# Moving the routing gap arithmetic and the running class counts of the steady batches from the Vector engine to the Pool engine

A Trainium2 kernel in raw Bass, reviewed for correctness before it was run.

## The reference

~~~python
import numpy as np
import jax
import jax.numpy as jnp
def _softmax(x, axis=-1):
    return jax.nn.softmax(x, axis=axis)
def _gelu(x):
    return jax.nn.gelu(x, approximate=True)
def _silu(x):
    return jax.nn.silu(x)
def _sigmoid(x):
    return jax.nn.sigmoid(x)
def _layernorm(x, axis=-1, eps=1e-05):
    m = jnp.mean(x, axis=axis, keepdims=True)
    v = jnp.var(x, axis=axis, keepdims=True)
    return (x - m) / jnp.sqrt(v + eps)
def _scatter_add(tgt, idx, src, axis=0):
    return tgt.at[idx].add(src)
def _segment_sum(src, seg, n):
    return jax.ops.segment_sum(src, seg, n)
kernel_name = 'mk_metaformer_d1_conv_nhwc256_r4_10b186'
def setup_inputs(seed: int=0):
    np.random.seed(seed)
    _w = jnp.asarray
    def _rec_inputs():
        import jax
        import jax.numpy as jnp
        _gk = jax.random.key(seed)
        x = -0.000125 + 0.9999 * jax.random.normal(jax.random.fold_in(_gk, 1), (32, 16, 16, 64), jnp.float32)
        return x
    x = _rec_inputs()
    def _L0_conv_setup():
        import jax, jax.numpy as jnp
        import numpy as np
        from jax import lax
        HEADS, DK, DV, WSZ = (8, 32, 32, 8)
        SCALE = DK ** (-0.5)
        def _conv(t, w):
            return lax.conv_general_dilated(t, w, (1, 1), 'SAME', dimension_numbers=('NHWC', 'HWIO', 'NHWC'))
        key = jax.random.key(seed)
        ks = jax.random.split(key, 8)
        B, H, W, C = (32, 16, 16, 64)
        s1 = 1.0 / np.sqrt(C)
        s3 = 1.0 / np.sqrt(9 * C)
        return {'x': jax.random.normal(ks[0], (B, H, W, C), jnp.float32), 'w_q': jax.random.normal(ks[1], (1, 1, C, DK * HEADS), jnp.float32) * s1, 'w_k': jax.random.normal(ks[2], (1, 1, C, DK * HEADS), jnp.float32) * s1, 'w_v': jax.random.normal(ks[3], (1, 1, C, DV * HEADS), jnp.float32) * s1, 'w_local': jax.random.normal(ks[4], (3, 3, DV * HEADS, DV * HEADS), jnp.float32) * s3, 'b_local': jnp.zeros((DV * HEADS,), jnp.float32), 'w_out': jax.random.normal(ks[5], (1, 1, DV * HEADS, C), jnp.float32) * s1, 'b_out': jnp.zeros((C,), jnp.float32)}
    _L0_conv_all = _L0_conv_setup()
    _L0_conv_in = {k: v for k, v in _L0_conv_all.items() if k in ('w_q', 'w_k', 'w_v', 'w_local', 'b_local', 'w_out', 'b_out')}
    del _L0_conv_all
    def _L0_ffn_setup():
        import jax, jax.numpy as jnp
        import numpy as np
        TOP_K = 2
        key = jax.random.key(seed)
        ks = jax.random.split(key, 4)
        B, L, D, H, E = (8, 1024, 64, 256, 8)
        s = 0.02
        return {'x': jax.random.normal(ks[0], (B, L, D), jnp.float32), 'Wg': jax.random.normal(ks[1], (D, E), jnp.float32) * s, 'bg': jnp.zeros((E,), jnp.float32), 'W1': jax.random.normal(ks[2], (E, D, H), jnp.float32) * s, 'b1': jnp.zeros((E, H), jnp.float32), 'W2': jax.random.normal(ks[3], (E, H, D), jnp.float32) * s, 'b2': jnp.zeros((E, D), jnp.float32)}
    _L0_ffn_all = _L0_ffn_setup()
    _L0_ffn_in = {k: v for k, v in _L0_ffn_all.items() if k in ('Wg', 'bg', 'W1', 'b1', 'W2', 'b2')}
    del _L0_ffn_all
    return {'x': x, 'L0_conv_w_q': _L0_conv_in['w_q'], 'L0_conv_w_k': _L0_conv_in['w_k'], 'L0_conv_w_v': _L0_conv_in['w_v'], 'L0_conv_w_local': _L0_conv_in['w_local'], 'L0_conv_b_local': _L0_conv_in['b_local'], 'L0_conv_w_out': _L0_conv_in['w_out'], 'L0_conv_b_out': _L0_conv_in['b_out'], 'L0_ffn_Wg': _L0_ffn_in['Wg'], 'L0_ffn_bg': _L0_ffn_in['bg'], 'L0_ffn_W1': _L0_ffn_in['W1'], 'L0_ffn_b1': _L0_ffn_in['b1'], 'L0_ffn_W2': _L0_ffn_in['W2'], 'L0_ffn_b2': _L0_ffn_in['b2']}
def reference(x, L0_conv_w_q, L0_conv_w_k, L0_conv_w_v, L0_conv_w_local, L0_conv_b_local, L0_conv_w_out, L0_conv_b_out, L0_ffn_Wg, L0_ffn_bg, L0_ffn_W1, L0_ffn_b1, L0_ffn_W2, L0_ffn_b2):
    import jax
    import jax.numpy as jnp
    def _L0_conv_ref(x, w_q, w_k, w_v, w_local, b_local, w_out, b_out):
        import jax, jax.numpy as jnp
        import numpy as np
        from jax import lax
        HEADS, DK, DV, WSZ = (8, 32, 32, 8)
        SCALE = DK ** (-0.5)
        def _conv(t, w):
            return lax.conv_general_dilated(t, w, (1, 1), 'SAME', dimension_numbers=('NHWC', 'HWIO', 'NHWC'))
        B, H, W, C = x.shape
        nx, ny = (H // WSZ, W // WSZ)
        q = _conv(x, w_q)
        k = _conv(x, w_k)
        v = _conv(x, w_v)
        local_out = _conv(v, w_local) + b_local
        def to_windows(t, d):
            t = t.reshape(B, nx, WSZ, ny, WSZ, HEADS, d)
            return t.transpose(0, 1, 3, 5, 2, 4, 6).reshape(B * nx * ny, HEADS, WSZ * WSZ, d)
        qw, kw, vw = (to_windows(q, DK), to_windows(k, DK), to_windows(v, DV))
        dots = jnp.einsum('bhid,bhjd->bhij', qw, kw) * SCALE
        attn = jax.nn.softmax(dots, axis=-1)
        out = jnp.einsum('bhij,bhjd->bhid', attn, vw)
        out = out.reshape(B, nx, ny, HEADS, WSZ, WSZ, DV)
        out = out.transpose(0, 1, 4, 2, 5, 3, 6).reshape(B, H, W, HEADS * DV)
        out = out + local_out
        out = _conv(out, w_out) + b_out
        return out
    def _L0_ffn_ref(x, Wg, bg, W1, b1, W2, b2):
        import jax, jax.numpy as jnp
        import numpy as np
        TOP_K = 2
        B, L, D = x.shape
        E = W1.shape[0]
        xf = x.reshape(-1, D)
        gate_logits = xf @ Wg + bg
        top_w, top_i = jax.lax.top_k(gate_logits, TOP_K)
        top_w = jax.nn.softmax(top_w, axis=-1)
        w_dense = jnp.sum(jax.nn.one_hot(top_i, E, dtype=xf.dtype) * top_w[..., None], axis=1)
        out = jnp.zeros_like(xf)
        for e in range(E):
            h = jax.nn.gelu(xf @ W1[e] + b1[e], approximate=False)
            out = out + w_dense[:, e:e + 1] * (h @ W2[e] + b2[e])
        return out.reshape(B, L, D)
    def _gn(v, G=32, eps=1e-05):
        B_, H_, W_, C_ = v.shape
        g = v.reshape(B_, H_, W_, G, C_ // G)
        m = jnp.mean(g, axis=(1, 2, 4), keepdims=True)
        s = jnp.var(g, axis=(1, 2, 4), keepdims=True)
        return ((g - m) / jnp.sqrt(s + eps)).reshape(v.shape)
    def _ln_c(v, eps=1e-06):
        m = jnp.mean(v, axis=-1, keepdims=True)
        s = jnp.var(v, axis=-1, keepdims=True)
        return (v - m) / jnp.sqrt(s + eps)
    def _ln_t(v, eps=1e-05):
        m = jnp.mean(v, axis=-1, keepdims=True)
        s = jnp.var(v, axis=-1, keepdims=True)
        return (v - m) / jnp.sqrt(s + eps)
    def _to_tokens(v):
        B_, H_, W_, C_ = v.shape
        return v.reshape(B_, H_ * W_, C_)
    def _from_tokens(t, like):
        return t.reshape(like.shape)
    x = x + _L0_conv_ref(_ln_c(x), L0_conv_w_q, L0_conv_w_k, L0_conv_w_v, L0_conv_w_local, L0_conv_b_local, L0_conv_w_out, L0_conv_b_out)
    t = _to_tokens(x)
    t = t + _L0_ffn_ref(_ln_t(t), L0_ffn_Wg, L0_ffn_bg, L0_ffn_W1, L0_ffn_b1, L0_ffn_W2, L0_ffn_b2)
    x = _from_tokens(t, x)
    return x
_drawn_inputs = setup_inputs
def setup_inputs(seed=0):
    import zlib
    import numpy as np
    out = dict(_drawn_inputs(seed))
    spreads = {'L0_conv_b_local': (0.0, 0.1),
     'L0_conv_b_out': (0.0, 0.34),
     'L0_ffn_bg': (0.0, 0.654),
     'L0_ffn_b1': (0.0, 0.8),
     'L0_ffn_b2': (0.0, 0.492)}
    factors = {'L0_ffn_Wg': 3.725, 'L0_ffn_W1': 8.0, 'L0_ffn_W2': 8.0}
    for name, (base, spread) in spreads.items():
        noise = np.random.default_rng([zlib.crc32(name.encode()), seed]).standard_normal(out[name].shape)
        drawn = base * np.exp(spread * noise) if base else spread * noise
        out[name] = jnp.asarray(drawn.astype(out[name].dtype))
    for name, factor in factors.items():
        out[name] = (out[name] * factor).astype(out[name].dtype)
    return out
~~~

## The kernel before

This version passed the check below.

Parts that the change does not touch are left out, as marked.

~~~python
import itertools
import numpy as np
import concourse.bass as bass
from concourse import mybir
from contextlib import ExitStack
F32 = mybir.dt.float32
F16 = mybir.dt.float16
U32 = mybir.dt.uint32
ACT = mybir.ActivationFunctionType
ALU = mybir.AluOpType
AX = mybir.AxisListType
B, HI, WI, C = 32, 16, 16, 64
HEADS, DK, WSZ = 8, 32, 8
HC = HEADS * DK
E, HID = 8, 256
P = 128
WT = WSZ * WSZ
NT = B * HI * WI // P
TG = 4
NG = NT // TG
GT = TG * P
IG = GT // (HI * WI)
PAIRS = HEADS // 2
TAPS = 9
PADW = WI + 4
PADH = HI + 2
KH = HID // P
BT = 2 * TG
CLS = E * (E - 1) // 2
CAP = NT * P
DYN = NT - 1
BLOCKS = CLS + DYN
NOROW = NT * P
ROW = 2 * C + 4
# ... lines 35 to 37 left out
REC = R_B2 + C // 2
SLOTS = 22
REACH = 6
LANES = 16
GANG = 4
EPS_C, EPS_T = 1e-6, 1e-5
SCALE = DK ** -0.5
XS = 16.0
WS = 16.0
# ... lines 47 to 53 left out
    return g == s
def tile(g, u):
    return sh(g, u // TG), u % TG
def idx(g, per, extra=0):
    return at(g, per, extra)
def wait(eng, sem, value):
    if value > 0:
        eng.wait_ge(sem, value)
def steps(body, first, last):
    for s in range(first, last + 1):
        body(s)
TP = (TAPS + 1) // 2
QT = NT // 4
LOADS = (0, QT // 2, QT, 2 * QT, 3 * QT, NT)
LAST = NG + 3
BATCH = [(2 * b, 2) for b in range(NG // 2)]
NB = len(BATCH)
LATE = NG // 2 - 3
SHARED = NG // 2 - 2
def stats_slot(b):
    return 4 * (BATCH[b][0] + BATCH[b][1] + 1) + 2
STEADY = dict(norm=(1, 2, 3), halves=(4, 5, 6, 7), low=(6, 8), turned=9, xs=10, gate=11, gate_out=11, logits=11, top=(12, 12),
              index=(13, 13), classes=(13, 14), tanh=15, ranks=15, ranks_out=15, weights=16, place=17,
              send=(18, 19, 20, 21, 22, 23, 24, 25))
PLANS = {b: STEADY for b in range(3)}
PLANS[3] = dict(STEADY, send=(18, 19, 20, 20, 21, 21, 22, 22))
PLANS[4] = dict(STEADY, top=(12, 12), index=(12, 12), classes=(13, 13), tanh=14, ranks=14, ranks_out=14, weights=15, place=15,
                send=(16, 16, 17, 17, 18, 18, 18, 18))
PLANS[5] = dict(norm=(2, 2, 3), halves=(4, 4, 5, 5), low=(5, 6), turned=7, xs=7, gate=8, gate_out=8, logits=9, top=(10, 10),
                index=(10, 10), classes=(10, 10), tanh=12, ranks=12, ranks_out=12, weights=13, place=13, send=(18,) * 8)
PLANS[6] = dict(norm=(1, 4), power=2, halves=(6, 6, 7, 7), low=(7, 8), turned=9, xs=9, gate=10, gate_out=10, logits=10, top=(11, 11),
                index=(11, 11), classes=(11, 11), tanh=11, ranks=11, ranks_out=11, weights=12, place=12, send=(13,) * 8)
PLANS[7] = dict(norm=(0, 1), power=1, halves=(2, 2, 3, 3), low=(3, 3), turned=4, xs=5, gate=5, gate_out=5, logits=5, top=(6, 6),
                index=(6, 6), classes=(6, 6), tanh=7, ranks=7, ranks_out=7, weights=7, place=7, send=(8,) * 8)
def parts(b, step, g, u):
    slots = PLANS[b].get(step, ())
    return [k for k, slot in enumerate(slots if isinstance(slots, tuple) else (slots,)) if stats_slot(b) + slot == 4 * g + u]
def due(step, g, u):
    return [(b, k) for b in range(NB) for k in parts(b, step, g, u)]
EARLY = 5
FIRST = TG * (BATCH[EARLY][0] + BATCH[EARLY][1]) - CLS
REST = DYN - FIRST
HEAD = 7
TABLE = FIRST + 5
def full_of(j):
    if j < FIRST:
        return j
    return j - CLS if j >= FIRST + CLS else None
def block_of(d):
    return d if d < FIRST else d + CLS
PAIR_OF = list(itertools.combinations(range(E), 2))
def groups(b):
    return range(BATCH[b][0], BATCH[b][0] + BATCH[b][1])
def tiles_of(b):
    return range(TG * BATCH[b][0], TG * (BATCH[b][0] + BATCH[b][1]))
def program(nc, x, w_qk, w_vh, w_v, w_local, b_local, w_out, b_out, wg, bg, w1, b2, w2b1, cst, cst16, rows_hbm, out):
    ctx = ExitStack()
    with ctx:
        def sb(name, shape, dt=F32):
            return ctx.enter_context(nc.sbuf_tensor(name, shape, dt))
        def sem(name):
            return ctx.enter_context(nc.semaphore(name))
# ... lines 116 to 220 left out
        RING = len(wcur)
        SENT_FROM = RING - 10
        banks = [ctx.enter_context(nc.psum_tensor(f"bank{i}", [P, 512], F32)) for i in range(8)]
# ... lines 224 to 281 left out
        x1_ready = sem("x1_ready")
        half_ready = sem("half_ready")
        xn_ready = sem("xn_ready")
        stats1_ready = sem("stats1_ready")
        rstd_ready = sem("rstd_ready")
        xw_ready = sem("xw_ready")
        stats2_ready = sem("stats2_ready")
        ln2_step = sem("ln2_step")
        ln2_ready = sem("ln2_ready")
        high2_ready = sem("high2_ready")
        half2_ready = sem("half2_ready")
        norm2_ready = sem("norm2_ready")
        xt2_done = sem("xt2_done")
        xs2_ready = sem("xs2_ready")
        gate_done = sem("gate_done")
        lg_ready = sem("lg_ready")
        route_step = sem("route_step")
        gap_ready = sem("gap_ready")
        tanh_ready = sem("tanh_ready")
        weights_ready = sem("weights_ready")
        class_ready = sem("class_ready")
        rank_done = sem("rank_done")
        rank_ready = sem("rank_ready")
        pos_ready = sem("pos_ready")
        sent = [sem("sent_early"), sem("sent_late")]
        rows_set = sem("rows_set")
        filled = sem("filled")
        last_ready = sem("last_ready")
        tb_ready = sem("tb_ready")
        power_in = sem("power_in")
        power_out = sem("power_out")
        masked = sem("masked")
        gate_out_ready = sem("gate_out_ready")
        tb_done = sem("tb_done")
        table_ready = sem("table_ready")
        row_in = [sem(f"row_in{i}") for i in range(SLOTS)]
        xt3_done = sem("xt3_done")
# ... lines 319 to 334 left out
        def rt_bank(b):
            return turn[XT] if b < LATE else turn[XSWAP]
        def gate_words(b):
            return rt_bank(b)[:, 0:TG * BATCH[b][1] * 2 * E]
        def rank_words(b):
            return turn[X16][:, 2 * P:2 * P + (TG * BATCH[b][1] + 1) * CLS]
        hidb = [[banks[0], banks[1]], [banks[5], banks[6]]]
        xtb = [banks[2], banks[3]]
# ... lines 343 to 358 left out
        def _(sp):
# ... lines 360 to 367 left out
            for k in range(2):
                sp.dma_start(rows[2:3, k * C:(k + 1) * C], b_out.unsqueeze(0)).then_inc(rows_in, 16)
            for k in range(2):
                sp.dma_start(wloc[:, k], w_local.rearrange("a b i o -> i (a b) o")[k * P:(k + 1) * P]).then_inc(wloc_in, 16)
            for k in range(2, len(LOADS) - 1):
                load_x(k)
            sp.dma_start(bg_sb[:], bg.unsqueeze(0).broadcast_to([P, E])).then_inc(ffn_in, 16)
            for h in range(2):
                sp.dma_start(wg_sb[h * C:(h + 1) * C, :], wg).then_inc(ffn_in, 16)
# ... lines 377 to 382 left out
            sp.wait_ge(rows_set, 4)
            sp.dma_start(rows_hbm.rearrange("(k n) r -> n k r", n=CAP)[0:P], zrow[:].unsqueeze(1).broadcast_to([P, CLS + 1, ROW])).then_inc(filled, 16)
            for j in range(BLOCKS):
                d, k = full_of(j), j - FIRST
# ... lines 387 to 405 left out
        def _(pool):
            nc.gpsimd.memset(ident[:], 0.0).then_inc(pool_step, 1)
            nc.gpsimd.memset(ones32[:], 1.0).then_inc(ident_ready, 1)
            pool.wait_ge(pool_step, 1)
            nc.gpsimd.affine_select(out=ident[:], in_=ident[:], compare_op=ALU.not_equal, fill=1.0, base=0,
                                    pattern=[[-1, P]], channel_multiplier=1).then_inc(ident_ready, 1)
            pool.wait_ge(ident_ready, 2)
            nc.gpsimd.tensor_copy(ident16[:], ident[:]).then_inc(ident_ready, 1)
            for w in range(2):
                pool.wait_ge(ident_ready, 3 + w)
                nc.gpsimd.tensor_copy(sel16[:, w].rearrange("p (k a c) -> p k a c", k=2, c=WSZ),
                                      ident16[:].rearrange("p (a n c) -> p a n c", n=2, c=WSZ)[:, :, w].unsqueeze(1)
                                      .broadcast_to([P, 2, WSZ, WSZ])).then_inc(ident_ready, 1)
            for k in range(2):
                rows_k = slice(k * C, (k + 1) * C)
                pool.wait_ge(ident_ready, 5 + k)
                nc.gpsimd.tensor_copy(both16[rows_k], ident16[rows_k, rows_k].unsqueeze(1).broadcast_to([C, 2, C])).then_inc(ident_ready, 1)
            pool.wait_ge(ident_ready, 7)
            nc.gpsimd.memset(xsp[:], 0.0).then_inc(zeroed, 1)
            nc.gpsimd.memset(half_pow[:], -0.5).then_inc(rows_set, 1)
# ... lines 426 to 428 left out
            def before_normalise(g, u):
                if u == 1:
                    wait(pool, norm_ready, at(g, 1, 0))
                    if is_step(g, 2):
                        pool.wait_ge(rstd_ready, 2)
                    if is_step(g, 4):
                        pool.wait_ge(rstd_ready, 3)
                if u == 2:
                    wait(pool, half_ready, at(g, 2, 1))
                    wait(pool, x16_done, at(g, 1, -1))
                    wait(pool, xswap_done, at(g, 1, -1))
            def normalise(g, u):
                b = g % 2
                def of_tile(a):
                    return a[:, bass.ds(idx(g, TG), TG)].unsqueeze(2).broadcast_to([P, TG, C])
                if u == 1:
                    nc.gpsimd.tensor_tensor(xc[:, b], x_sb[:, bass.ds(idx(g, TG), TG), :], of_tile(mean), ALU.subtract).then_inc(half_ready, 1)
                if u == 2:
                    nc.gpsimd.tensor_tensor(xn[:, b], xc[:, b], of_tile(rstd), ALU.mult).then_inc(xn_ready, 1)
                    nc.gpsimd.tensor_tensor(hl[:, b, :, 0, :], xc[:, b], of_tile(rstd), ALU.mult).then_inc(half_ready, 1)
                if u == 3:
                    wait(pool, xn_ready, at(g, 1, 0))
                    wait(pool, half_ready, at(g, 2, 2))
                    nc.gpsimd.tensor_tensor(hl[:, b, :, 1, :], xn[:, b], hl[:, b, :, 0, :], ALU.subtract).then_inc(norm_ready, 1)
            pool_n = [0]
            def link(ins):
                pool_n[0] += 1
                ins.then_inc(ln2_step, 1)
            def linked():
                pool.wait_ge(ln2_step, pool_n[0])
            def token_norm(b, part):
                n = TG * BATCH[b][1]
# ... lines 461 to 463 left out
                if part == 0:
                    wait(pool, stats2_ready, groups(b)[-1] + 1)
                    if b == 0:
                        pool.wait_ge(rows_set, 4)
                    link(nc.gpsimd.tensor_tensor(a, me, mo, ALU.subtract))
                    link(nc.gpsimd.tensor_tensor(v, qe, qo, ALU.add))
                    link(nc.gpsimd.tensor_tensor(m, me, mo, ALU.add))
                    linked()
                    link(nc.gpsimd.tensor_tensor(a, a, a, ALU.mult))
                    linked()
                    link(nc.gpsimd.tensor_scalar(a, a, C / 4.0, C * EPS_T, ALU.mult, ALU.add))
                if part == 1:
                    linked()
                    link(nc.gpsimd.tensor_tensor(v, v, a, ALU.add))
                    linked()
                    link(nc.gpsimd.tensor_tensor(r, v, half_pow[:, 0:n], ALU.pow))
                    linked()
                    link(nc.gpsimd.tensor_tensor(a, r, r, ALU.mult))
                    linked()
                    link(nc.gpsimd.tensor_tensor(a, a, v, ALU.mult))
                if part == 2:
                    linked()
                    link(nc.gpsimd.tensor_scalar(a, a, -0.5 * XS * C ** 0.5, 1.5 * XS * C ** 0.5, ALU.mult, ALU.add))
                    link(nc.gpsimd.tensor_scalar(m, m, -0.5, 0.0, ALU.mult, ALU.add))
                    linked()
                    link(nc.gpsimd.tensor_tensor(rstd[:, lo:hi], r, a, ALU.mult))
                    linked()
                    nc.gpsimd.tensor_tensor(nm[:, lo:hi], m, rstd[:, lo:hi], ALU.mult).then_inc(ln2_ready, 1)
            def power(b):
                n = TG * BATCH[b][1]
                pool.wait_ge(power_in, b - SHARED + 1)
                nc.gpsimd.tensor_tensor(vs[:, 3, 0:n], vs[:, 2, 0:n], half_pow[:, 0:n], ALU.pow).then_inc(power_out, 1)
            def low_half(g):
                tiles = slice(g * TG, (g + 1) * TG)
                wait(pool, high2_ready, g + 1)
                nc.gpsimd.tensor_tensor(row16[:, tiles, C:2 * C], xn2[:, g % 2], row16[:, tiles, 0:C],
                                        ALU.subtract).then_inc(norm2_ready, 1)
            def send(b, k):
                t = tiles_of(b)[k]
                if k == 0:
                    wait(pool, pos_ready, b + 1)
                    wait(pool, weights_ready, b + 1)
                    wait(pool, norm2_ready, groups(b)[-1] + 1)
                    if b == 0:
                        pool.wait_ge(filled, 16)
                nc.gpsimd.indirect_dma_start(out=rows_hbm, out_offset=bass.IndirectOffsetOnAxis(ap=posu[:, t:t + 1], axis=0),
                                             in_=rowb[:, t], in_offset=None, bounds_check=CLS * CAP - 1,
                                             oob_is_err=False).then_inc(sent[int(b > EARLY)], 16)
            def body(g):
                nn = sh(g, 2)
                for u in range(TG):
                    for b, k in due("norm", g, u):
                        if b < SHARED:
                            token_norm(b, k)
                    for b, k in due("power", g, u):
                        power(b)
                    for b, k in due("low", g, u):
                        if b < LATE:
                            low_half(groups(b)[k])
                    for b, k in due("send", g, u):
                        send(b, k)
                    t, v = tile(g, u)
                    if real(t):
                        if real(nn):
                            before_normalise(nn, u)
                            normalise(nn, u)
                        wait(pool, rs_ready, at(t, TG, v + 1))
                        wait(pool, pt_done, at(t, TG, v - 1))
                        nc.gpsimd.tensor_tensor(pn[:, v % 2, :].rearrange("p (h j) -> p h j", h=HEADS), pe_[:, v % 2],
                                                rs[:, v % 2].unsqueeze(2).broadcast_to([P, HEADS, WT]), ALU.mult).then_inc(pn_ready, 1)
            for u in range(1, TG):
                before_normalise(1, u)
                normalise(1, u)
            steps(body, 0, LAST)
            for j in range(BLOCKS):
                wait(pool, comb_ready, j + 1)
                if full_of(j) is None:
                    k = j - FIRST
                    pool.wait_ge(masked, k + 1)
                    idx_j = oidx[:, k:k + 1]
                else:
                    idx_j = xr[:, j % SLOTS, 2 * C + 2:2 * C + 3].bitcast(U32)
                nc.gpsimd.indirect_dma_start(out=out, out_offset=bass.IndirectOffsetOnAxis(ap=idx_j, axis=0),
                                             in_=ob[:, j % LANES], in_offset=None, bounds_check=NT * P - 1,
                                             oob_is_err=False).then_inc(stored[j % LANES], 16)
            for k in range(LANES):
                pool.wait_ge(stored[k], 16 * len(range(k, BLOCKS, LANES)))
        @block.scalar
        def _(act):
# ... lines 553 to 562 left out
            def token_halves(b, k):
                tiles = tiles_of(b)
                wait(act, ln2_ready, b + 1)
                for t in tiles[2 * k:2 * k + 2]:
# ... lines 567 to 569 left out
                    if b < LATE:
                        ins = nc.scalar.activation(xn2[:, g % 2, t % TG], x1[:, t], ACT.Identity, scale=rstd[:, t:t + 1],
                                                   bias=nm[:, t:t + 1])
                    else:
                        ins = nc.scalar.activation(row16[:, t, 0:C], x1[:, t], ACT.Identity, scale=rstd[:, t:t + 1], bias=nm[:, t:t + 1])
                    if t % TG == TG - 1:
# ... lines 576 to 580 left out
            def second_xs(b):
                n = TG * BATCH[b][1]
                wait(act, xt2_done, b + 1)
                wait(act, gate_done, b)
                nc.scalar.copy(xs2[:, 0:n * P], rt_bank(b)[:].bitcast(F16)[:, 0:n * P]).then_inc(xs2_ready, 1)
            def gate_out(b):
                n = TG * BATCH[b][1]
                wait(act, gate_done, b + 1)
                wait(act, lg_ready, b - 1)
                nc.scalar.copy(gx[:, b % 2, 0:n], gate_words(b).rearrange("p (t k e) -> p t k e", t=n, k=2)).then_inc(gate_out_ready, 1)
            def gate_tanh(b):
                n = TG * BATCH[b][1]
                wait(act, gap_ready, b + 1)
                wait(act, weights_ready, b)
                nc.scalar.activation(th[:, 0:n], gs[:, 2, 0:n], ACT.Tanh, scale=0.5).then_inc(tanh_ready, 1)
            def ranks_out(b):
                n = TG * BATCH[b][1]
                wait(act, rank_done, b + 1)
                wait(act, pos_ready, b)
                nc.scalar.copy(rk[:, 0:n + 1], rank_words(b).rearrange("p (t k) -> p t k", k=CLS)).then_inc(rank_ready, 1)
            def conv_weights_out(u):
                if u == 0:
                    for j in range(2):
                        act.wait_ge(vl_done, j + 1)
                        nc.scalar.copy(vl[:, 2 * j:2 * j + 2], vlb[j][:].rearrange("p (m o) -> p m o", m=2)).then_inc(vl_ready, 1)
                if u == 1:
                    act.wait_ge(vl_done, 3)
                    nc.scalar.copy(vl[0:C, TP - 1], vlb[2][0:C, 0:HC]).then_inc(vl_ready, 1)
                for j in range(2):
                    if u == j + 1:
                        act.wait_ge(vlT_done, j + 1)
                        nc.scalar.copy(vlT[:, 2 * j:2 * j + 2], vltb[j][:].rearrange("p (m a c) -> p m a c", m=2, a=2)).then_inc(vlT_ready, 1)
                if u == 2:
                    act.wait_ge(vlT_done, 3)
                    nc.scalar.copy(vlT[:, TP - 1, :, 0:C], vltb[2][:, 0:2 * C].rearrange("p (a c) -> p a c", a=2)).then_inc(vlT_ready, 1)
                if u == 3:
                    act.wait_ge(cw_done, 1)
                    nc.scalar.mul(cv32[:, 8 * C:], banks[3][0:C, 0:C], WS).then_inc(cw_ready, 1)
# ... lines 619 to 631 left out
            def body(g):
                nxt = sh(g, 1)
                for u in range(TG):
# ... lines 635 to 637 left out
                    values_out(g, u)
                    for b, k in due("xs", g, u):
                        if b <= 4:
                            second_xs(b)
# ... lines 642 to 725 left out
        def _(dve):
            n = [0]
            def link(ins):
                n[0] += 1
                ins.then_inc(dve_step, 1)
                dve.wait_ge(dve_step, n[0])
            rn = [0]
            def rstep(ins):
                rn[0] += 1
                ins.then_inc(route_step, 1)
                return rn[0]
            def rlink(ins):
                dve.wait_ge(route_step, rstep(ins))
            def variance(eps, lo, hi):
                me, qe, mo, qo = (st[:, lo:hi, k] for k in (1, 2, 4, 5))
# ... lines 741 to 746 left out
                link(nc.vector.tensor_scalar(b_, b_, 1.0 / C, eps, ALU.mult, ALU.add))
                link(nc.vector.scalar_tensor_tensor(v, a, 0.25, b_, ALU.mult, ALU.add))
                nc.vector.tensor_copy(a, v).then_inc(sq_in, 1)
            def rsqrt(count, lo, hi):
                r, a, b_, v = (t[:, lo:hi] for t in (rstd, va, vb, vc))
                dve.wait_ge(sq_done, count)
                link(nc.vector.reciprocal(r, b_))
                link(nc.vector.tensor_tensor(b_, r, r, ALU.mult))
                link(nc.vector.tensor_tensor(a, b_, v, ALU.mult))
                link(nc.vector.tensor_scalar(a, a, -0.5 * XS, 1.5 * XS, ALU.mult, ALU.add))
                nc.vector.tensor_tensor(r, r, a, ALU.mult).then_inc(rstd_ready, 1)
                dve.wait_ge(rstd_ready, count)
            def statistics(lo, hi):
                dve.wait_ge(x_in[max(k for k in range(len(x_in)) if LOADS[k] <= lo)], 16)
                for v in range(lo, hi):
                    nc.vector.bn_stats(st[:, v, :], x_sb[:, v, :]).then_inc(stats1_ready, 1)
# ... lines 763 to 766 left out
            def normalise(g, src, hb):
                b = g % 2
                for v in range(TG):
                    ins = nc.vector.tensor_scalar(xn[:, b, v], src[:, idx(g, TG, v), :], mean[:, bass.ds(idx(g, TG, v), 1)],
                                                  rstd[:, bass.ds(idx(g, TG, v), 1)], ALU.subtract, ALU.mult)
                ins.then_inc(half_ready, 1)
                wait(dve, half_ready, at(g, 2, hb + 1))
                nc.vector.tensor_copy(hl[:, b, :, 0, :], xn[:, b]).then_inc(half_ready, 1)
                wait(dve, half_ready, at(g, 2, hb + 2))
                nc.vector.tensor_tensor(hl[:, b, :, 1, :], xn[:, b], hl[:, b, :, 0, :],
                                        ALU.subtract).then_inc(norm_ready, 1)
            def gate_logits(b):
                n = TG * BATCH[b][1]
                gl = gx[:, b % 2, 0:n]
                wait(dve, gate_out_ready, b + 1)
                rlink(nc.vector.scalar_tensor_tensor(lg[:, 0:n], gl[:, :, 0], 1.0 / (XS * WS),
                                                     bg_sb[:].unsqueeze(1).broadcast_to([P, n, E]), ALU.mult, ALU.add))
                nc.vector.scalar_tensor_tensor(lg[:, 0:n], gl[:, :, 1], 1.0 / (XS * WS), lg[:, 0:n], ALU.mult, ALU.add).then_inc(lg_ready, 1)
            def top_two(b, k):
                wait(dve, lg_ready, b + 1)
                for v in range(k * TG, (k + 1) * TG):
                    ins = nc.vector.max(top[:, v], lg[:, v])
                rstep(ins)
            def top_index(b, k):
                dve.wait_ge(route_step, rn[0])
                for v in range(k * TG, (k + 1) * TG):
                    ins = nc.vector.max_index(topi[:, v], top[:, v], lg[:, v])
                rstep(ins)
            def classes(b, part):
                n = TG * BATCH[b][1]
                low, high = (pair[:, k, 0:n] for k in range(2))
                fall, tied, signed = (gs[:, k, 0:n] for k in range(3))
                c2 = cid[:, 0:n]
                if part == 0:
                    dve.wait_ge(route_step, rn[0])
                    both = topi[:, 0:n, 0:2]
                    rstep(nc.vector.tensor_reduce(low, both, axis=AX.X, op=ALU.min))
                    rstep(nc.vector.tensor_reduce(high, both, axis=AX.X, op=ALU.max))
                    rstep(nc.vector.tensor_tensor(tied, topi[:, 0:n, 0], topi[:, 0:n, 1], ALU.is_gt))
                    rstep(nc.vector.tensor_tensor(fall, top[:, 0:n, 1], top[:, 0:n, 0], ALU.subtract))
                if part == 1:
                    dve.wait_ge(route_step, rn[0])
                    rstep(nc.vector.tensor_tensor(tied, tied, fall, ALU.mult))
                    rlink(nc.vector.scalar_tensor_tensor(c2, low, float(E), high, ALU.mult, ALU.add))
                    wait(dve, tanh_ready, b)
                    nc.vector.scalar_tensor_tensor(signed, tied, 2.0, fall, ALU.mult, ALU.subtract).then_inc(gap_ready, 1)
                    if b == 0:
                        dve.wait_ge(cst_in, 32)
                    wait(dve, rank_done, b)
                    if b > 0 and BATCH[b][1] < BATCH[b - 1][1]:
                        rlink(nc.vector.memset(oh[:, n], 0.0))
                    nc.vector.tensor_tensor(oh[:, 0:n], c2.unsqueeze(2).broadcast_to([P, n, CLS]),
                                            cst_sb[:, 0].unsqueeze(1).broadcast_to([P, n, CLS]), ALU.is_equal).then_inc(class_ready, 1)
            def weights(b):
                n = TG * BATCH[b][1]
                tiles = slice(tiles_of(b)[0], tiles_of(b)[-1] + 1)
                wait(dve, tanh_ready, b + 1)
                rstep(nc.vector.tensor_scalar(rowb[:, tiles, 2 * C], th[:, 0:n], 0.5, 0.5, ALU.mult, ALU.add))
                nc.vector.tensor_scalar(rowb[:, tiles, 2 * C + 1], th[:, 0:n], -0.5, 0.5, ALU.mult, ALU.add).then_inc(weights_ready, 1)
            def positions(b):
                n = TG * BATCH[b][1]
                tiles = slice(tiles_of(b)[0], tiles_of(b)[-1] + 1)
                wait(dve, rank_ready, b + 1)
                if b == 0:
                    rstep(nc.vector.tensor_copy(cnt[:], cst_sb[:, 1]))
                dve.wait_ge(route_step, rn[0])
                rlink(nc.vector.tensor_tensor(pr_[:, 0:n], rk[:, 0:n], cnt[:].unsqueeze(1).broadcast_to([P, n, CLS]), ALU.add))
                rstep(nc.vector.tensor_tensor(cnt[:], cnt[:], rk[:, n], ALU.add))
                rlink(nc.vector.tensor_tensor(pr_[:, 0:n], pr_[:, 0:n], oh[:, 0:n], ALU.mult))
                with nc.allow_low_precision(reason="one term of each sum is not zero, and it is a whole number below 2 ** 24"):
                    nc.vector.tensor_reduce(posu[:, tiles], pr_[:, 0:n], axis=AX.X, op=ALU.add).then_inc(pos_ready, 1)
            def token_norm(b, part):
                n = TG * BATCH[b][1]
                lo, hi = tiles_of(b)[0], tiles_of(b)[-1] + 1
                me, qe, mo, qo = (st[:, lo:hi, k] for k in (1, 2, 4, 5))
                m, a, v, r = (vs[:, k, 0:n] for k in range(4))
                if part == 0:
                    wait(dve, stats2_ready, groups(b)[-1] + 1)
                    rstep(nc.vector.tensor_tensor(a, me, mo, ALU.subtract))
                    rstep(nc.vector.tensor_tensor(v, qe, qo, ALU.add))
                    rstep(nc.vector.tensor_tensor(m, me, mo, ALU.add))
                    dve.wait_ge(route_step, rn[0] - 2)
                    rlink(nc.vector.tensor_tensor(a, a, a, ALU.mult))
                    rlink(nc.vector.tensor_scalar(a, a, C / 4.0, C * EPS_T, ALU.mult, ALU.add))
                    nc.vector.tensor_tensor(v, v, a, ALU.add).then_inc(power_in, 1)
                if part == 1:
# ... lines 853 to 855 left out
                    rlink(nc.vector.tensor_tensor(a, a, v, ALU.mult))
                    rstep(nc.vector.tensor_scalar(a, a, -0.5 * XS * C ** 0.5, 1.5 * XS * C ** 0.5, ALU.mult, ALU.add))
                    rlink(nc.vector.tensor_scalar(m, m, -0.5, 0.0, ALU.mult, ALU.add))
                    rlink(nc.vector.tensor_tensor(rstd[:, lo:hi], r, a, ALU.mult))
                    nc.vector.tensor_tensor(nm[:, lo:hi], m, rstd[:, lo:hi], ALU.mult).then_inc(ln2_ready, 1)
            def plain_halves(b, k):
                wait(dve, ln2_ready, b + 1)
                for t in tiles_of(b)[2 * k:2 * k + 2]:
                    g = t // TG
                    if t % TG == 0:
                        wait(dve, norm2_ready, g - 1)
                    rstep(nc.vector.tensor_scalar(xn2[:, g % 2, t % TG], x1[:, t], rstd[:, t:t + 1], nm[:, t:t + 1], ALU.mult, ALU.add))
            def low_half(g):
                tiles = slice(g * TG, (g + 1) * TG)
# ... lines 870 to 872 left out
                nc.vector.tensor_tensor(row16[:, tiles, C:2 * C], xn2[:, g % 2], row16[:, tiles, 0:C],
                                        ALU.subtract).then_inc(norm2_ready, 1)
            base, k0 = cst_sb[:, 1], cst_sb[:, 5]
            jcol = cst_sb[:, 4, 0:1]
            def last_blocks():
                dve.wait_ge(route_step, rn[0])
                nc.vector.scalar_tensor_tensor(lastu[:], cnt[0:1], float(-P), base[0:1], ALU.add, ALU.max).then_inc(last_ready, 1)
            def full_blocks(part):
                count_full(part)
# ... lines 882 to 946 left out
            def body(g):
# ... lines 948 to 952 left out
                if is_step(g, 3):
                    dve.wait_ge(ffn_in, 16 * 4)
                    link(nc.vector.tensor_scalar(wg_sb[:], wg_sb[:], WS, None, ALU.mult))
                    link(nc.vector.tensor_copy(wg_hl[:, 0], wg_sb[:]))
                    nc.vector.tensor_tensor(wg_hl[:, 1], wg_sb[:], wg_hl[:, 0], ALU.subtract).then_inc(gatew_ready, 1)
                    nc.vector.memset(oh[:, BT], 0.0).then_inc(gatew_ready, 1)
                for u in range(TG):
                    t, v = tile(g, u)
                    if real(t):
                        src = dots[v % 2][:].rearrange("p (h j) -> p h j", h=HEADS)
                        wait(dve, dots_done, at(t, TG, v + 1))
                        nc.vector.tensor_reduce(mx[:, v % 2], src, axis=AX.X, op=ALU.max).then_inc(mx_ready, 1)
                        wait(dve, mx_ready, at(t, TG, v + 1))
                        wait(dve, exp_ready, at(t, TG, v - 1))
                        nc.vector.tensor_tensor(sc[:, v % 2], src, mx[:, v % 2].unsqueeze(2).broadcast_to([P, HEADS, WT]),
                                                ALU.subtract).then_inc(sub_ready, 1)
                    t, v = tile(g, u - 1)
                    if real(t):
                        wait(dve, exp_ready, at(t, TG, v + 1))
                        nc.vector.reduce_sum(sm[:, v % 2], pe_[:, v % 2], axis=AX.X).then_inc(sum_ready, 1)
                        wait(dve, sum_ready, at(t, TG, v + 1))
                        wait(dve, pn_ready, at(t, TG, v - 1))
# ... lines 975 to 1003 left out
                    if is_step(g, 0) and u == 3:
# ... lines 1005 to 1007 left out
                        dve.wait_ge(cv_ready, 1)
                        nc.vector.tensor_tensor(cv[0:C, :, 1, :], cvt, cv[0:C, :, 0, :], ALU.subtract).then_inc(cv_ready, 1)
                    if is_step(g, 3):
                        dve.wait_ge(w1_high, u + 1)
                        nc.vector.scalar_tensor_tensor(rec16[:, 2 * u:2 * u + 2, HID:2 * HID], w1s[:, 2 * u:2 * u + 2], WS,
                                                       rec16[:, 2 * u:2 * u + 2, 0:HID], ALU.mult, ALU.subtract).then_inc(w1_ready, 1)
                        if u == 3:
                            dve.wait_ge(w1_high, 5)
                            low = rec16[32:C, :, 2 * R_B2:2 * REC]
                            nc.vector.tensor_tensor(low, b2s[32:C], low, ALU.subtract).then_inc(w1_ready, 1)
                    if is_step(g, -1) and u == 0:
                        statistics(QT // 2, QT)
# ... lines 1020 to 1063 left out
                    if u == 3 and nn == 0:
                        normalise(nn, x_sb, 0)
                        dve.wait_ge(g_halves, 2)
                        nc.vector.tensor_tensor(g_lo[:], g32, g_hi[:], ALU.subtract).then_inc(g_ready, 1)
                    if is_step(g, 0) and u == 0:
                        rsqrt(2, QT // 2, QT)
# ... lines 1070 to 1111 left out
        def _(pe):
# ... lines 1113 to 1132 left out
            def conv_weights(u):
# ... lines 1134 to 1146 left out
                for j in range(3):
                    if (j == 0 and u == 1) or (j > 0 and u == 2):
                        pe.wait_ge(vl_ready, min(j + 2, 3))
                        if j == 2:
                            pe.wait_ge(vlT_ready, 1)
# ... lines 1152 to 1193 left out
            def gate_logits(b, g, u):
                n = TG * BATCH[b][1]
                wait(pe, xs2_ready, b + 1)
                if b < LATE and real(sh(g, -2)):
                    wait(pe, x1_ready, at(sh(g, -2), 2, 2 if u == 3 else 0))
                if b == 0:
                    pe.wait_ge(gatew_ready, 2)
# ... lines 1201 to 1203 left out
                last.then_inc(gate_done, 1)
            def ranks(b, g):
                n = TG * BATCH[b][1]
                wait(pe, class_ready, b + 1)
                wait(pe, rank_ready, b)
                wait(pe, a_ready, min(at(sh(g, 1), PAIRS, 0), PAIRS * NG))
                if b == 0:
                    pe.wait_ge(cst_in, 32)
# ... lines 1212 to 1415 left out
_INS = ['L0_conv_w_local', 'L0_conv_b_local', 'L0_conv_w_out',
        'L0_conv_b_out', 'L0_ffn_Wg', 'L0_ffn_bg', 'L0_ffn_W1']
def kernel(**inputs):
# ... lines 1419 to 1441 left out
    for name, a in laid.items():
        a = np.ascontiguousarray(a)
        arrays[f"in_{name}"] = a
        args.append(nc.dram_tensor(f"in_{name}", a.shape, mybir.dt.from_np(a.dtype), kind="ExternalInput").ap())
    args.append(nc.dram_tensor("rows_hbm", ((CLS + 1) * CAP, ROW), F32, kind="Internal").ap())
    args.append(nc.dram_tensor("out", (B * HI * WI, C), F32, kind="ExternalOutput").ap())
# ... lines 1448 to 1451 left out
~~~

## The change

The change takes elementwise routing work off the Vector engine, which is busy with the softmax in the steady phase. For batches below `ASIDE`, Pool computes the signed gap between the top two logits and adds each batch's class totals to `cnt`. Three new semaphores, `pairs_ready`, `counts_used` and `counts_ready`, hand the buffers between Vector, Pool and Scalar. The later batches keep the old Vector path, and the steady plan moves `tanh` and `weights` one slot later to make room.

~~~diff
--- before.py
+++ after.py
@@ -68,13 +68,14 @@
 LAST = NG + 3
 BATCH = [(2 * b, 2) for b in range(NG // 2)]
 NB = len(BATCH)
 LATE = NG // 2 - 3
+ASIDE = 4
 SHARED = NG // 2 - 2
 def stats_slot(b):
     return 4 * (BATCH[b][0] + BATCH[b][1] + 1) + 2
 STEADY = dict(norm=(1, 2, 3), halves=(4, 5, 6, 7), low=(6, 8), turned=9, xs=10, gate=11, gate_out=11, logits=11, top=(12, 12),
-              index=(13, 13), classes=(13, 14), tanh=15, ranks=15, ranks_out=15, weights=16, place=17,
+              index=(13, 13), classes=(13, 14), gaps=14, tanh=16, ranks=15, ranks_out=15, weights=17, place=17, counts=18,
               send=(18, 19, 20, 21, 22, 23, 24, 25))
 PLANS = {b: STEADY for b in range(3)}
 PLANS[3] = dict(STEADY, send=(18, 19, 20, 20, 21, 21, 22, 22))
 PLANS[4] = dict(STEADY, top=(12, 12), index=(12, 12), classes=(13, 13), tanh=14, ranks=14, ranks_out=14, weights=15, place=15,
@@ -296,8 +297,11 @@
         gate_done = sem("gate_done")
         lg_ready = sem("lg_ready")
         route_step = sem("route_step")
         gap_ready = sem("gap_ready")
+        pairs_ready = sem("pairs_ready")
+        counts_used = sem("counts_used")
+        counts_ready = sem("counts_ready")
         tanh_ready = sem("tanh_ready")
         weights_ready = sem("weights_ready")
         class_ready = sem("class_ready")
         rank_done = sem("rank_done")
@@ -497,8 +501,25 @@
                 tiles = slice(g * TG, (g + 1) * TG)
                 wait(pool, high2_ready, g + 1)
                 nc.gpsimd.tensor_tensor(row16[:, tiles, C:2 * C], xn2[:, g % 2], row16[:, tiles, 0:C],
                                         ALU.subtract).then_inc(norm2_ready, 1)
+            def gaps(b):
+                n = TG * BATCH[b][1]
+                fall, tied, signed = (gs[:, k, 0:n] for k in range(3))
+                wait(pool, pairs_ready, b + 1)
+                wait(pool, tanh_ready, b)
+                link(nc.gpsimd.tensor_tensor(fall, top[:, 0:n, 1], top[:, 0:n, 0], ALU.subtract))
+                linked()
+                link(nc.gpsimd.tensor_tensor(tied, tied, fall, ALU.mult))
+                linked()
+                link(nc.gpsimd.tensor_tensor(fall, tied, fall, ALU.subtract))
+                linked()
+                nc.gpsimd.tensor_tensor(signed, tied, fall, ALU.add).then_inc(gap_ready, 1)
+            def counts(b):
+                n = TG * BATCH[b][1]
+                wait(pool, counts_used, b + 1)
+                wait(pool, counts_ready, b)
+                nc.gpsimd.tensor_tensor(cnt[:], cnt[:], rk[:, n], ALU.add).then_inc(counts_ready, 1)
             def send(b, k):
                 t = tiles_of(b)[k]
                 if k == 0:
                     wait(pool, pos_ready, b + 1)
@@ -519,8 +540,12 @@
                         power(b)
                     for b, k in due("low", g, u):
                         if b < LATE:
                             low_half(groups(b)[k])
+                    for b, k in due("gaps", g, u):
+                        gaps(b)
+                    for b, k in due("counts", g, u):
+                        counts(b)
                     for b, k in due("send", g, u):
                         send(b, k)
                     t, v = tile(g, u)
                     if real(t):
@@ -596,8 +621,9 @@
             def ranks_out(b):
                 n = TG * BATCH[b][1]
                 wait(act, rank_done, b + 1)
                 wait(act, pos_ready, b)
+                wait(act, counts_ready, min(b, ASIDE))
                 nc.scalar.copy(rk[:, 0:n + 1], rank_words(b).rearrange("p (t k) -> p t k", k=CLS)).then_inc(rank_ready, 1)
             def conv_weights_out(u):
                 if u == 0:
                     for j in range(2):
@@ -783,8 +809,9 @@
                                                      bg_sb[:].unsqueeze(1).broadcast_to([P, n, E]), ALU.mult, ALU.add))
                 nc.vector.scalar_tensor_tensor(lg[:, 0:n], gl[:, :, 1], 1.0 / (XS * WS), lg[:, 0:n], ALU.mult, ALU.add).then_inc(lg_ready, 1)
             def top_two(b, k):
                 wait(dve, lg_ready, b + 1)
+                wait(dve, gap_ready, min(b, ASIDE))
                 for v in range(k * TG, (k + 1) * TG):
                     ins = nc.vector.max(top[:, v], lg[:, v])
                 rstep(ins)
             def top_index(b, k):
@@ -800,17 +827,21 @@
                 if part == 0:
                     dve.wait_ge(route_step, rn[0])
                     both = topi[:, 0:n, 0:2]
                     rstep(nc.vector.tensor_reduce(low, both, axis=AX.X, op=ALU.min))
-                    rstep(nc.vector.tensor_reduce(high, both, axis=AX.X, op=ALU.max))
                     rstep(nc.vector.tensor_tensor(tied, topi[:, 0:n, 0], topi[:, 0:n, 1], ALU.is_gt))
-                    rstep(nc.vector.tensor_tensor(fall, top[:, 0:n, 1], top[:, 0:n, 0], ALU.subtract))
+                    if b >= ASIDE:
+                        rstep(nc.vector.tensor_tensor(fall, top[:, 0:n, 1], top[:, 0:n, 0], ALU.subtract))
+                    nc.vector.tensor_reduce(high, both, axis=AX.X, op=ALU.max).then_inc(pairs_ready, 1)
                 if part == 1:
                     dve.wait_ge(route_step, rn[0])
-                    rstep(nc.vector.tensor_tensor(tied, tied, fall, ALU.mult))
+                    wait(dve, pairs_ready, b + 1)
+                    if b >= ASIDE:
+                        rstep(nc.vector.tensor_tensor(tied, tied, fall, ALU.mult))
                     rlink(nc.vector.scalar_tensor_tensor(c2, low, float(E), high, ALU.mult, ALU.add))
-                    wait(dve, tanh_ready, b)
-                    nc.vector.scalar_tensor_tensor(signed, tied, 2.0, fall, ALU.mult, ALU.subtract).then_inc(gap_ready, 1)
+                    if b >= ASIDE:
+                        wait(dve, tanh_ready, b)
+                        nc.vector.scalar_tensor_tensor(signed, tied, 2.0, fall, ALU.mult, ALU.subtract).then_inc(gap_ready, 1)
                     if b == 0:
                         dve.wait_ge(cst_in, 32)
                     wait(dve, rank_done, b)
                     if b > 0 and BATCH[b][1] < BATCH[b - 1][1]:
@@ -829,10 +860,16 @@
                 wait(dve, rank_ready, b + 1)
                 if b == 0:
                     rstep(nc.vector.tensor_copy(cnt[:], cst_sb[:, 1]))
                 dve.wait_ge(route_step, rn[0])
-                rlink(nc.vector.tensor_tensor(pr_[:, 0:n], rk[:, 0:n], cnt[:].unsqueeze(1).broadcast_to([P, n, CLS]), ALU.add))
-                rstep(nc.vector.tensor_tensor(cnt[:], cnt[:], rk[:, n], ALU.add))
+                wait(dve, counts_ready, min(b, ASIDE))
+                added = nc.vector.tensor_tensor(pr_[:, 0:n], rk[:, 0:n], cnt[:].unsqueeze(1).broadcast_to([P, n, CLS]), ALU.add)
+                if b < ASIDE:
+                    added.then_inc(counts_used, 1)
+                    wait(dve, counts_used, b + 1)
+                else:
+                    rlink(added)
+                    rstep(nc.vector.tensor_tensor(cnt[:], cnt[:], rk[:, n], ALU.add))
                 rlink(nc.vector.tensor_tensor(pr_[:, 0:n], pr_[:, 0:n], oh[:, 0:n], ALU.mult))
                 with nc.allow_low_precision(reason="one term of each sum is not zero, and it is a whole number below 2 ** 24"):
                     nc.vector.tensor_reduce(posu[:, tiles], pr_[:, 0:n], axis=AX.X, op=ALU.add).then_inc(pos_ready, 1)
             def token_norm(b, part):
~~~

## The check

The check is the build for the chip, then a run in the instruction-level simulator with its race detector on. The run must end, and the outputs must be finite and agree with the reference within bounds. The ways it can end:

A. it passes
B. a data race: two accesses to the same memory (SBUF, PSUM or DRAM) that nothing orders, a PSUM bank conflict among them
C. a semaphore race: a wait that different increments can meet, or an increment or clear that is not ordered with a wait and can change what the wait sees
D. deadlock or hang: instructions wait on each other for ever, whether the build finds the cycle, the simulator stops, or the run times out
E. NaN or inf turns up in an output or on the way
F. wrong values: finite, but they differ from the reference by more than the check allows
G. a read of memory that was never written or still holds another tile's data, or an access out of bounds
H. the build refuses the kernel: no space, an operand or instruction that the hardware rules do not allow, or a check of the builder such as low-precision accumulation
I. the chip stops the program with an error

## The review, before the run

The constants are NT = 64, TG = 4, NG = 16, NB = 8 and LAST = 19. `stats_slot(b)` is 8b + 14. Vector uses the new path when `b < ASIDE`, which means batches 0 to 3.

**Batches 0 to 3, `gs` and `top`: safe.**
- `pairs_ready` sits on the last reduction of `classes` part 0, so `low`, `high` and `tied` are complete before Pool starts.
- Pool links its four operations through `ln2_step`. The algebra, tied + (tied − fall), equals the old 2·tied − fall.
- `top_two(b)` waits for `gap_ready` at `min(b, ASIDE)`. Vector therefore overwrites `top`, `tied` or `fall` only after Pool has finished the previous batch.
- Pool waits for `tanh_ready` at b, so `gs[:, 2]` is not overwritten before Scalar has read it.

**Batches 0 to 3, `cnt` and `rk`: safe.**
- Vector reads `cnt` and increments `counts_used`. Pool waits for b + 1, adds, and increments `counts_ready`.
- `positions(b)` and `ranks_out(b)` wait for `counts_ready` at b, which protects both `cnt` and `rk[:, n]`.
- `positions(4)` needs 4, and Pool supplies exactly 4.

**Slot order for batches 0 to 3: no cycle found.** `gaps` at 14 follows `classes` part 0 at 13. `counts` at 18 follows `place` at 17. `tanh` at 16 and `weights` at 17 follow `gaps`.

**Batch 4: the place that deserves the least trust.** `PLANS[4] = dict(STEADY, top=(12, 12), ...)` does not override `gaps` or `counts`, so it inherits `gaps=14` and `counts=18`. The Pool loop calls `gaps(b)` and `counts(b)` for everything `due` returns. It has no guard like the neighbouring `if b < LATE:` and `if b < SHARED:`. Plans 5 to 7 are fresh dicts without these keys.

With `stats_slot(4)` = 46, Pool runs `gaps(4)` at slot 60 (g = 15, u = 0) and `counts(4)` at slot 64 (g = 16, u = 0). Both lie within LAST. Vector also does this work for batch 4, because `b >= ASIDE`.

*`gaps(4)`.*
- Vector runs both parts of `classes(4)` at slot 59, writes `signed` and raises `gap_ready` to 5.
- Pool's waits, `pairs_ready` ≥ 5 and `tanh_ready` ≥ 4, are then met. It rewrites `fall`, multiplies the already multiplied `tied` by `fall` again, and writes `signed` a second time.
- Against Vector this is ordered indirectly. Pool's `pn` for tile (14, 3) needs `rs_ready` from Vector at (15, 0), which follows `classes(4)`.
- Against Scalar nothing visible orders it. `gate_tanh(4)` is also at slot 60, waits for `gap_ready` ≥ 5 and `weights_ready` ≥ 4, and reads `gs[:, 2, 0:n]`.
- Pool does not wait for `tanh_ready` ≥ 5 before its second write. The first Vector wait for that value is in `weights(4)` at slot 61, after the `rs` that released Pool.
- Nor does Scalar wait for Pool's extra write. The engines synchronise only through semaphores (the Trainium skill, architecture page), so Pool's write and Scalar's read of `gs[:, 2]` race.
- Where the index flag is 1, the second value is 2·fall² − fall instead of fall, so the data would be wrong as well.

*`gap_ready`.* It gains an extra increment, to 6. `gate_tanh(5)` waits for 6 and can now pass before Vector has written batch 5. The increments themselves appear ordered: Vector's for batch 4, then Pool's, then Vector's at slot 64 behind `pn_ready`. A semaphore report is therefore less likely than a data race.

*`counts(4)`.* Pool waits for `counts_used` ≥ 5, but Vector increments it only for `b < ASIDE`, four times in all. Pool stops for good at slot 64, before the remaining sends and the output scatters. Even without a race check the run could not end.

**Order of failure.** The unordered accesses to `gs[:, 2]` come at slot 60. Pool's permanent wait comes at slot 64 and shows only once the other engines run dry. With the race detector on, the data race should be reported first. A detector that reports only at the end of the run would leave the hang as the first failure.

Dtypes are safe: Pool touches `top`, `gs`, `cnt` and `rk`, and no PSUM operand. No new operand looks illegal to build.

Chances: A 2%, B 57%, C 10%, D 25%, E 1%, F 3%, G 1%, H 1%, I 0%.

Forecast: B

## The result

The version failed with a data race.

~~~text
RaceCondition: Single-core race (core 0)
WRITE(gs) without proper synchronization with prior op READ(gs) which is Activation instruction #385, but this WRITE is only synchronized with Activation instructions through #376.
Prior Instruction I-3186 : ACT Activation wait:S[weights_ready]>=4 out=[dt.float32@th_set:[[8, 128], [1, 8]]] in=[dt.float32@gs_set+16:[[24, 128], [1, 8]], 0, 0.5, 0] func=ActivationFunctionType.Tanh  update:S[tanh_ready]++1
Current Instruction I-1562 :  PL TensorTensor wait:S[ln2_step]>=87 out=[dt.float32@gs_set+16:[[24, 128], [1, 8]]] in=[dt.float32@gs_set+8:[[24, 128], [1, 8]], dt.float32@gs_set:[[24, 128], [1, 8]]] op=AluOpType.add  update:S[gap_ready]++1
~~~

## The repair

A later version passed the same check. Against the failing version:

~~~diff
--- before.py
+++ after.py
@@ -536,21 +536,23 @@
                     for b, k in due("norm", g, u):
                         if b < SHARED:
                             token_norm(b, k)
                     for b, k in due("power", g, u):
                         power(b)
                     for b, k in due("low", g, u):
                         if b < LATE:
                             low_half(groups(b)[k])
                     for b, k in due("gaps", g, u):
-                        gaps(b)
+                        if b < ASIDE:
+                            gaps(b)
                     for b, k in due("counts", g, u):
-                        counts(b)
+                        if b < ASIDE:
+                            counts(b)
                     for b, k in due("send", g, u):
                         send(b, k)
                     t, v = tile(g, u)
                     if real(t):
                         if real(nn):
                             before_normalise(nn, u)
                             normalise(nn, u)
                         wait(pool, rs_ready, at(t, TG, v + 1))
                         wait(pool, pt_done, at(t, TG, v - 1))
~~~

## Why

**The fault.** `PLANS[4] = dict(STEADY, top=(12, 12), ...)` copies `STEADY`, and the change added `gaps=14` and `counts=18` to `STEADY`. The override for batch 4 names neither key, so batch 4 inherits both. The new calls in the Pool loop, `gaps(b)` and `counts(b)`, carry no guard. On the Vector side the split is `b >= ASIDE` with `ASIDE = 4`, so Vector still does this work for batch 4. Both engines therefore compute `signed` for that batch.

**Identifying the instructions.**
- The prior read waits for `S[weights_ready]>=4`. In `gate_tanh` that is `wait(act, weights_ready, b)`, so b is 4.
- The tensor `gs` has a row of 24 elements and planes of 8. Offset 16 is `gs[:, 2]`, which is `signed`.
- The current write reads `gs` at 8 and 0, writes 16, uses `ALU.add` and raises `gap_ready`. That is the last line of `gaps`.
- Its wait is `S[ln2_step]>=87`. Pool's `token_norm` has 5, 4 and 3 linked operations in its parts, 12 per batch, and `gaps` has 3. `stats_slot(5)` is 54, so the norms of batches 0 to 5 end at slot 57. `gaps(4)` falls at 46 + 14 = 60. Six norms and five calls of `gaps` give 72 + 15 = 87. This is `gaps(4)`.

**The order of events.** Vector's `classes(4)` writes `signed` and raises `gap_ready` to 5. That releases Scalar's tanh for batch 4, also at slot 60. Pool enters `gaps(4)` after `pairs_ready` ≥ 5 and `tanh_ready` ≥ 4. The second wait covers the tanh calls up to batch 3 and not that of batch 4. Nothing makes Pool wait for the tanh of batch 4, so its write is ordered only through Activation instruction #376, and the read is #385.

**The repair.** `if b < ASIDE:` before `gaps(b)` removes the second writer of `gs[:, 2]` for batch 4. It also removes the extra increment that would have taken `gap_ready` to 6 one batch early. This is a cure: the duplicate computation is gone, and Vector and Pool now split on the same condition.

The guard before `counts(b)` has nothing to do with this message. It removes a separate fault. `counts(4)` waits for `counts_used` ≥ 5, but Vector raises that semaphore only for `b < ASIDE`, four times. Pool would have stopped at slot 64. The failing run ended before showing this, and no run of a version with only the first guard is shown.

**Not settled.** The report does not show whether any value was wrong. The simulator had listed the read as the prior operation. Which semaphore gave Pool its knowledge up to #376 is not shown either.

## On a chip

It would do harm: by the Trainium skill's architecture page engines run independently and synchronise only through semaphores, so Pool could rewrite `gs[:, 2]` before or during the tanh read, and by the code the rewritten value is 2·fall² − fall wherever the index flag is 1. By the code alone, Pool would also wait for ever in `counts(4)`; neither effect was run on a chip.

## The review in hindsight

The review was right in cause, place and letter. The deciding step was to compare the override with the base plan: "`PLANS[4] = dict(STEADY, top=(12, 12), ...)` does not override `gaps` or `counts`, so it inherits". It then set the unguarded calls beside `if b < LATE:` and `if b < SHARED:`.

It also separated the readers, and the report fits this. It argued that Vector's accesses were ordered indirectly through `pn` and `rs_ready`, and that Scalar's read was not. The tool names exactly Scalar's tanh and Pool's write to `gs[:, 2]`. Placing the race at slot 60 and the permanent wait at slot 64 let it choose between B and D, and the run reported the race first.

## What to carry to other kernels

When a step is added to a table of defaults that other entries copy, list every entry that inherits it and check each against the condition that decides which engine does the work. When work moves to another engine for some trips only, put one condition on the new side and its exact complement on the old side, and count the increments of each new semaphore against its largest wait. A wait for the previous batch's consumer does not protect the current batch's read of a buffer if a second writer appears.
